# A change to a kernel

A Trainium2 kernel in Tile for eight cores. Each change is traced through the code before it is run; then its result is given, and at the end why.

## The inputs

From the reference program:

~~~python
kernel_name = 'mk_adaln_d1_jaxref_r4_47b42b'
~~~

The reference program's inputs, by name, type and shape, before any split over the cores:

~~~text
L0_attn_input_: bfloat16 [4, 512, 512]
L0_attn_in_proj_w: bfloat16 [3136, 512]
L0_attn_conv1d_weight: bfloat16 [2048, 1, 4]
L0_attn_conv1d_bias: bfloat16 [2048]
L0_attn_z_bias: bfloat16 [1024]
L0_attn_D: bfloat16 [64]
L0_attn_out_proj_w: bfloat16 [512, 1024]
L0_ffn_weight: bfloat16 [512, 512]
L0_ffn_bias: bfloat16 [512]
L0_c: bfloat16 [4, 512]
L0_wmod: bfloat16 [512, 3072]
~~~

## The kernel

This version passes the check below.

~~~python
import numpy as np
import ml_dtypes
import concourse.bass as bass
import concourse.tile as tile
from concourse import mybir
from concourse.libnrt import ArmIdentity
from concourse.kernels.custom_comms.operand import get_peer_info
F32 = mybir.dt.float32
BF = mybir.dt.bfloat16
AF = mybir.ActivationFunctionType
OP = mybir.AluOpType
ET = mybir.EngineType
NARMS = 128
BIG = 1.0e30
def input_shard_spec():
    ab = ("core_a", "core_b")
    return {
        "L0_attn_input_": (ab, None, None),
        "L0_c": (ab, None),
    }
I32 = mybir.dt.int32
def _consts():
    bf = ml_dtypes.bfloat16
    i = np.arange(128)
    same = (i[:, None] // 64) == (i[None, :] // 64)
    tri = ((i[:, None] <= i[None, :]) & same).astype(np.float32)
    striu = ((i[:, None] > i[None, :]) & same).astype(np.float32)
    ind = np.zeros((128, 2, 128), np.float32)
    ind[:64, 0, :] = 1.0
    ind[64:, 1, :] = 1.0
    f32c = np.concatenate([tri, striu, ind.reshape(128, 256)], axis=1)
    ohe = np.zeros((64, 4, 128), np.float32)
    for g in range(4):
        for m in range(128):
            ohe[(m // 16) * 4 + g, g, m] = -1.0
            ohe[32 + (m // 16) * 4 + g, g, m] = -1.0
    roh = np.zeros((16, 8, 64), np.float32)
    for r in range(16):
        roh[r, r % 8, :] = 1.0
    lc = np.zeros((68, 2, 64), np.float32)
    for k in range(64):
        lc[k, :, k + 1:] = 0.0
        for z in range(64):
            if z > k:
                lc[k, :, z] = -BIG
    for cp in range(2):
        for hl in range(2):
            lc[64 + cp * 2 + hl, cp, :] = -1.0
    roh = np.repeat(roh[:, :, None, :], 16, axis=2)
    return f32c.astype(bf), ohe.reshape(64, 512).astype(bf), roh.reshape(16, 8192).astype(bf), lc.reshape(68, 128).astype(bf)
def kernel(tc, ins, outs):
    nc = tc.nc
    x_d = ins["L0_attn_input_"]
    w_d = ins["L0_attn_in_proj_w"]
    cw_d = ins["L0_attn_conv1d_weight"]
    cb_d = ins["L0_attn_conv1d_bias"]
    zb_d = ins["L0_attn_z_bias"]
    D_d = ins["L0_attn_D"]
    wo_d = ins["L0_attn_out_proj_w"]
    wf_d = ins["L0_ffn_weight"]
    fb_d = ins["L0_ffn_bias"]
    c_d = ins["L0_c"]
    wm_d = ins["L0_wmod"]
    out_d = outs[0]
    f32c_np, ohe_np, roh_np, lc_np = _consts()
    f32c_d = nc.inline_tensor(f32c_np)
    ohe_d = nc.inline_tensor(ohe_np)
    roh_d = nc.inline_tensor(roh_np)
    lc_d = nc.inline_tensor(lc_np)
    scr = nc.dram_tensor("s_scr", (64, 512), BF)
    par_s = nc.sync.partition_id() % 2
    par_g = nc.gpsimd.partition_id() % 2
    par_p = nc.tensor.partition_id() % 2
    ds = bass.ds
    arms = [ArmIdentity(k, n=NARMS) for k in range(NARMS)]
    by_logical = {a.logical: a for a in arms}
    groups = [list(range(8))]
    def peer(arm, r):
        base = arm.logical - arm.logical % 8
        return get_peer_info(arm.pa, by_logical[base + r].pa)
    from contextlib import ExitStack
    with ExitStack() as es:
        sb = es.enter_context(tc.sbuf_pool(name="sb", bufs=1))
        wk = es.enter_context(tc.sbuf_pool(name="wk", bufs=2))
        ek = es.enter_context(tc.sbuf_pool(name="ek", bufs=3))
        el = es.enter_context(tc.sbuf_pool(name="el", bufs=8))
        ps = es.enter_context(tc.psum_pool(name="ps", bufs=8))
        rg = sb.tile([128, 2, 4, 128], BF, name="rg")
        fin = sb.tile([128, 8, 2, 512], BF, name="fin")
        cc = es.enter_context(tc.collective(replica_groups=groups, shared_outs=[rg[:], fin[:]], sems=5))
        es.enter_context(tc.manual_schedule(engines={ET.PE, ET.Activation, ET.DVE, ET.SP, ET.Pool}))
        def pf(name):
            return ps.tile([128, 512], F32, name=name, tag="b")
        def pb(name):
            return ps.tile([128, 1024], BF, name=name, tag="b")
        V, A, G = nc.vector, nc.scalar, nc.gpsimd
        x = sb.tile([128, 4, 512], BF, name="x", tag="m_x")
        x_v = x_d[0].rearrange("(t p) d -> p t d", p=128)
        cT = sb.tile([128, 4], BF, name="cT")
        A.dma_start(out=cT[:], in_=c_d[0].rearrange("(k p) -> p k", p=128))
        nc.sync.dma_start(out=x[:, 0:2], in_=x_v[:, 0:2])
        nc.sync.dma_start(out=x[:, 2:4], in_=x_v[:, 2:4])
        wn = sb.tile([128, 12, 512], BF, name="wn", tag="m_wn")
        wdt = sb.tile([32, 512], BF, name="wdt")
        def wload(dst, base, blocks, step):
            nc.sync.dma_start(
                out=dst,
                in_=w_d[ds(base + par_s * step, blocks * 128), :].rearrange("(b p) d -> p b d", p=128),
            )
        wm1 = sb.tile([128, 4, 1024], BF, name="wm1", tag="m_w1")
        wm_v = wm_d.rearrange("(k p) e -> p k e", p=128)
        nc.sync.dma_start(out=wm1[:, 0:2], in_=wm_v[:, 0:2, 0:1024])
        nc.sync.dma_start(out=wm1[:, 2:4], in_=wm_v[:, 2:4, 0:1024])
        wload(wn[:, 4:6, :], 1024, 2, 256)
        wload(wn[:, 6:8, :], 1536, 2, 256)
        nc.sync.dma_start(out=wdt[:], in_=w_d[ds(3072 + par_s * 32, 32), :])
        f32c = sb.tile([128, 512], BF, name="f32c")
        nc.sync.dma_start(out=f32c[:], in_=f32c_d[:, :])
        tri = f32c[:, 0:128]
        striu = f32c[:, 128:256]
        wload(wn[:, 0:4, :], 0, 4, 512)
        wload(wn[:, 8:12, :], 2048, 4, 512)
        R = sb.tile([84, 8, 16, 64], BF, name="R")
        L = sb.tile([84, 16, 128], BF, name="L")
        nc.sync.dma_start(out=R[68:84].rearrange("p h a s -> p (h a s)"), in_=roh_d[:, :])
        nc.sync.dma_start(out=L[0:68], in_=lc_d[:, :].unsqueeze(1).to_broadcast([68, 16, 128]))
        ohe_t = sb.tile([64, 4, 128], BF, name="ohe")
        nc.sync.dma_start(out=ohe_t[:].rearrange("p g m -> p (g m)"), in_=ohe_d[:, :])
        cw = sb.tile([128, 8, 4], BF, name="cw")
        cbt = sb.tile([128, 8], BF, name="cbt")
        zbt = sb.tile([128, 4], BF, name="zbt")
        ident = sb.tile([128, 128], BF, name="ident")
        G.memset(ident[:], 1.0)
        G.affine_select(out=ident[:], in_=ident[:], pattern=[[-1, 128]], compare_op=OP.is_equal,
                        fill=0.0, base=0, channel_multiplier=1)
        regions = ((0, 4, 0, 512), (4, 2, 1024, 256), (6, 2, 1536, 256))
        for (o, n, base, step) in regions:
            G.dma_start(out=cw[:, o:o + n, :],
                        in_=cw_d[ds(base + par_g * step, n * 128), 0, :].rearrange("(b p) k -> p b k", p=128))
        for (o, n, base, step) in regions:
            G.dma_start(out=cbt[:, o:o + n],
                        in_=cb_d[ds(base + par_g * step, n * 128)].rearrange("(b p) -> p b", p=128))
        G.dma_start(out=zbt[:], in_=zb_d[ds(par_g * 512, 512)].rearrange("(b p) -> p b", p=128))
        Db = sb.tile([128, 32], BF, name="Db")
        G.dma_start(out=Db[:], in_=D_d[ds(par_g * 32, 32)].partition_broadcast(128))
        fbt = sb.tile([128, 4], BF, name="fbt")
        G.dma_start(out=fbt[:], in_=fb_d[:].rearrange("(b p) -> p b", p=128))
        raw = sb.tile([128, 8, 515], BF, name="raw", tag="m_raw")
        G.memset(raw[:, :, 0:3], 0.0)
        dg = sb.tile([128, 32, 128], BF, name="dg")
        VCONV = (4, 6, 0)
        GCONV = ()
        for (o, n) in ((5, 1), (7, 1), (1, 3)):
            G.affine_select(
                out=dg[:, o * 4:(o + n) * 4, :],
                in_=cw[:, o:o + n, :].rearrange("p b k -> p (b k)").unsqueeze(2).to_broadcast([128, n * 4, 128]),
                pattern=[[0, n * 4], [-1, 128]], compare_op=OP.is_equal, fill=0.0, base=0,
                channel_multiplier=1,
            )
        cbf = sb.tile([128, 8], F32, name="cbf")
        G.tensor_copy(out=cbf[:], in_=cbt[:])
        cwf = sb.tile([128, 8, 4], F32, name="cwf")
        G.tensor_copy(out=cwf[:], in_=cw[:])
        half = sb.tile([128, 4], F32, name="half")
        G.memset(half[:], -0.5)
        zbf = sb.tile([128, 4], F32, name="zbf")
        G.tensor_copy(out=zbf[:], in_=zbt[:])
        for a in (0, 4):
            G.tensor_copy(out=R[0:64, a:a + 4].rearrange("k h a s -> k (h a) s"),
                          in_=ident[0:64, 0:64].unsqueeze(1).to_broadcast([64, 64, 64]))
        Xp = sb.tile([128, 4, 16, 64], BF, name="Xp")
        G.memset(Xp[:], 0.0)
        wmg = sb.tile([128, 4, 1024], BF, name="wmg")
        won = sb.tile([128, 2, 4, 512], BF, name="won")
        wo_v = wo_d.rearrange("(b p) e -> p b e", p=128)
        wfn = sb.tile([128, 4, 512], BF, name="wfn")
        xm = sb.tile([128, 2, 512], BF, name="xm")
        nc.sync.dma_start(out=wmg[:, :, 0:512], in_=wm_v[:, :, 1024:1536])
        nc.sync.dma_start(out=wmg[:, :, 512:1024], in_=wm_v[:, :, 2560:3072])
        nc.sync.dma_start(out=wfn[:], in_=wf_d.rearrange("(b p) e -> p b e", p=128))
        def late1():
            nc.sync.dma_start(out=won[:, 0], in_=wo_v[:, :, ds(par_s * 512, 512)])
        def late2():
            nc.sync.dma_start(out=won[:, 1], in_=wo_v[:, :, ds((1 - par_s) * 512, 512)])
            for r in range(2):
                nc.sync.dma_start(out=xm[:, r, :], in_=x_d[0, ds(r * 256 + par_s * 128, 128), :])
        scT = sb.tile([128, 4], BF, name="scT")
        A.activation(out=scT[:], in_=cT[:], func=AF.Silu)
        def rsqrt(mv, n, nm):
            y = sb.tile([128, n], F32, name="ry" + nm)
            m = sb.tile([128, n], F32, name="rm" + nm)
            V.tensor_scalar(out=m[:], in0=mv[:, :, 0], scalar1=-1.0, scalar2=None, op0=OP.mult)
            G.tensor_scalar(out=y[:], in0=mv[:, :, 1], scalar1=1e-5, scalar2=None, op0=OP.add)
            G.tensor_tensor(out=y[:], in0=y[:], in1=half[:, 0:n], op=OP.pow)
            G.tensor_tensor(out=m[:], in0=m[:], in1=y[:], op=OP.mult)
            return y, m
        def rsqrt_v(mv, n, nm):
            v, y, t, q, m = (sb.tile([128, n], F32, name=f"r{i}{nm}") for i in range(5))
            g = sb.tile([128, n], I32, name="rg" + nm)
            V.tensor_scalar(out=v[:], in0=mv[:, :, 1], scalar1=1e-5, scalar2=None, op0=OP.add)
            V.tensor_scalar(out=g[:], in0=v[:].bitcast(I32), scalar1=-0.5, scalar2=float(0x5F3759DF), op0=OP.mult, op1=OP.add)
            gf = g[:].bitcast(F32)
            V.tensor_tensor(out=t[:], in0=gf, in1=gf, op=OP.mult)
            V.tensor_tensor(out=t[:], in0=t[:], in1=v[:], op=OP.mult)
            V.tensor_scalar(out=q[:], in0=t[:], scalar1=0.375, scalar2=-1.25, op0=OP.mult, op1=OP.add)
            V.tensor_tensor(out=q[:], in0=q[:], in1=t[:], op=OP.mult)
            V.scalar_tensor_tensor(out=y[:], in0=q[:], scalar=1.875, in1=gf, op0=OP.add, op1=OP.mult)
            V.scalar_tensor_tensor(out=m[:], in0=mv[:, :, 0], scalar=-1.0, in1=y[:], op0=OP.mult, op1=OP.mult)
            return y, m
        def warm(n):
            junk = pf("junk")
            for _ in range(n):
                nc.tensor.matmul(junk[:, 0:128], lhsT=ident[:], rhs=ident[:], start=True, stop=True)
        st1 = sb.tile([128, 4, 6], F32, name="st1")
        mv1 = sb.tile([128, 4, 2], F32, name="mv1")
        for t in range(4):
            V.bn_stats(out=st1[:, t, :], in_=x[:, t, :])
        for t in range(4):
            V.bn_aggr(out=mv1[:, t, :], in_=st1[:, t, :])
        rs1, nm1 = rsqrt_v(mv1, 4, "a")
        xn = sb.tile([128, 4, 512], BF, name="xn", tag="m_xn")
        for t in (0, 1, 2):
            V.tensor_scalar(out=xn[:, t, :], in0=x[:, t, :], scalar1=mv1[:, t, 0:1], scalar2=rs1[:, t:t + 1],
                            op0=OP.subtract, op1=OP.mult)
        for t in (3,):
            A.activation(out=xn[:, t, :], in_=x[:, t, :], func=AF.Identity, scale=rs1[:, t:t + 1], bias=nm1[:, t:t + 1])
        def evac(eng, out, in_):
            if eng is A:
                A.copy(out=out, in_=in_)
            else:
                V.tensor_copy(out=out, in_=in_)
        WT = sb.tile([128, 4, 1536], BF, name="WT")
        wtd = sb.tile([128, 4, 32], BF, name="wtd")
        def wtrans(bp, eng):
            tps = pb("wtps")
            v = tps[:].rearrange("p (b k q) -> p b k q", b=2, k=4)
            for b2 in range(2):
                for k in range(4):
                    nc.tensor.transpose(v[:, b2, k, :], wn[:, bp * 2 + b2, k * 128:(k + 1) * 128], ident[:])
            if eng is None:
                return v
            evac(eng, WT[:, :, bp * 256:(bp + 1) * 256].rearrange("p k (b q) -> p b k q", b=2), v)
        def wdt_trans():
            tpd = pb("wtps")
            vd = tpd[:, 0:128].rearrange("p (k q) -> p k q", k=4)
            for k in range(4):
                nc.tensor.transpose(vd[:, k, :], wdt[:, k * 128:(k + 1) * 128], ident[0:32, 0:32])
            A.copy(out=wtd[:], in_=vd)
        mps = pf("mps")
        def mods1(ks):
            for k in ks:
                for j in range(8):
                    nc.tensor.matmul(mps[:, j:j + 1], lhsT=wm1[:, k, j * 128:(j + 1) * 128], rhs=scT[:, k:k + 1],
                                     start=(k == 0 and j == 0), stop=(k == 3), skip_group_check=True)
        warm(40)
        mods1((0, 1))
        warm(6)
        hv = []
        for tp in range(2):
            tps = pb("hps")
            v = tps[:].rearrange("p (t k q) -> p t k q", t=2, k=4)
            hv.append(v)
            for t2 in range(2):
                for k in range(4):
                    nc.tensor.transpose(v[:, t2, k, :], xn[:, tp * 2 + t2, k * 128:(k + 1) * 128], ident[:])
        mods1((2, 3))
        mod1 = sb.tile([128, 8], F32, name="mod1")
        V.tensor_copy(out=mod1[:, 0:4], in_=mps[:, 0:4])
        V.tensor_scalar(out=mod1[:, 4:8], in0=mps[:, 4:8], scalar1=1.0, scalar2=None, op0=OP.add)
        hT = sb.tile([128, 4, 512], BF, name="hT", tag="m_h")
        for k in range(4):
            for tp in range(2):
                o = hT[:, k, tp * 256:(tp + 1) * 256].rearrange("p (t q) -> p t q", t=2)
                if tp == 1 and k < 2:
                    A.activation(out=o, in_=hv[tp][:, :, k, :], func=AF.Identity, scale=mod1[:, 4 + k:5 + k],
                                 bias=mod1[:, k:k + 1])
                else:
                    V.tensor_scalar(out=o, in0=hv[tp][:, :, k, :], scalar1=mod1[:, 4 + k:5 + k],
                                    scalar2=mod1[:, k:k + 1], op0=OP.mult, op1=OP.add)
        wtrans(2, A)
        wdt_trans()
        wtrans(3, V)
        dt = sb.tile([128, 4, 32], F32, name="dt")
        dtf = dt[:].rearrange("p t h -> p (t h)")
        def dtcalc():
            dps = pf("dps")
            dpv = dps[:, 0:128].rearrange("p (t h) -> p t h", t=4)
            for t in range(4):
                for k in range(4):
                    nc.tensor.matmul(dpv[:, t, :], lhsT=hT[:, k, t * 128:(t + 1) * 128], rhs=wtd[:, k, :],
                                     start=(k == 0), stop=(k == 3))
            A.activation(out=dtf, in_=dps[:, 0:128], func=AF.Softplus)
        vacc = {}
        cv = sb.tile([128, 8, 512], BF, name="cv")
        zs = sb.tile([128, 4, 512], BF, name="zs")
        bs = cv[:, 4:6, :]
        cs = cv[:, 6:8, :]
        pj = {}
        def proj(e):
            pj[e] = p1 = pf("p1")
            for k in range(4):
                nc.tensor.matmul(p1[:], lhsT=WT[:, k, e * 128:(e + 1) * 128], rhs=hT[:, k, :], start=(k == 0), stop=(k == 3))
        def take(e):
            p1 = pj[e]
            if e >= 8:
                A.activation(out=zs[:, e - 8, :], in_=p1[:], func=AF.Silu, bias=zbf[:, e - 8:e - 7])
            elif e in VCONV:
                acc = ek.tile([128, 512], F32, name="acc")
                A.activation(out=acc[:], in_=p1[:], func=AF.Identity, scale=cwf[:, e, 3:4], bias=cbf[:, e:e + 1])
                vacc[e] = acc
            else:
                A.copy(out=raw[:, e, 3:515], in_=p1[:])
        def vconv(e):
            acc = vacc[e]
            for d in (1, 2, 3):
                V.scalar_tensor_tensor(out=acc[:, d:512], in0=pj[e][:, 0:512 - d], scalar=cwf[:, e, 3 - d:4 - d],
                                       in1=acc[:, d:512], op0=OP.mult, op1=OP.add)
        def conv(e):
            pj[e] = p2 = pf("p2")
            for k in range(4):
                nc.tensor.matmul(p2[:], lhsT=dg[:, e * 4 + k, :], rhs=raw[:, e, k:k + 512], start=(k == 0), stop=(k == 3))
        def silu(e):
            if e in vacc:
                A.activation(out=cv[:, e, :], in_=vacc[e][:], func=AF.Silu)
            else:
                A.activation(out=cv[:, e, :], in_=pj[e][:], func=AF.Silu, bias=cbf[:, e:e + 1])
        dt2 = sb.tile([128, 2, 4, 2, 8, 4], BF, name="dt2")
        ST = sb.tile([64, 512], BF, name="ST")
        dec = sb.tile([128, 2, 4, 2, 8], F32, name="dec")
        decs = sb.tile([128, 4, 32], BF, name="decs")
        rdt = sb.tile([128, 4, 32], F32, name="rdt")
        def dup():
            dv = dt[:].rearrange("p t (g h) -> p t h g", g=4)
            for a in range(2):
                V.tensor_copy(out=dt2[:, 0, :, a], in_=dv)
            for a in range(2):
                V.tensor_tensor(out=dt2[:, 1, :, a], in0=dv, in1=dt2[:, 0, :, a], op=OP.subtract)
        def cums():
            sps = pf("sps")
            for t in range(4):
                for z in range(2):
                    nc.tensor.matmul(sps[0:64, t * 128:(t + 1) * 128],
                                     lhsT=dt2[:, z, t].rearrange("p a h g -> p (a h g)"), rhs=tri,
                                     start=(z == 0), stop=(z == 1))
            V.tensor_copy(out=ST[:], in_=sps[0:64, :])
            V.tensor_tensor(out=ST[32:64, :], in0=sps[32:64, :], in1=ST[32:64, :], op=OP.subtract)
            nc.sync.dma_start(out=scr[:, :], in_=ST[:])
            late1()
            nc.sync.dma_start(out=L[68:84].rearrange("p a z -> p (a z)"),
                              in_=scr[:, :].rearrange("(a g) t -> a (g t)", g=4))
            for cp in range(2):
                nc.sync.dma_start(
                    out=R[64 + cp * 2:66 + cp * 2].rearrange("o h a s -> o (h a) s"),
                    in_=bass.AP(tensor=scr, offset=cp * 64, ap=[[16384, 2], [128, 128], [1, 64]]))
        tps_ = []
        def totals():
            tp_ = pf("tot")
            tps_.append(tp_)
            dtr = [dt2[:, z, :, 0].rearrange("p t h g -> p t g h") for z in range(2)]
            tv = tp_[:, 0:256].rearrange("p (c n) -> p c n", c=2)
            for cp in range(2):
                for z in range(2):
                    nc.tensor.matmul(tv[:, cp, :], lhsT=f32c[:, 256 + cp * 128:384 + cp * 128], rhs=dtr[z],
                                     start=(z == 0), stop=(z == 1))
            for z in range(2):
                nc.tensor.matmul(tp_[:, 256:384], lhsT=striu, rhs=dtr[z], start=(z == 0), stop=(z == 1))
            for g2 in range(2):
                for cp in range(2):
                    src = tv[g2 * 64:(g2 + 1) * 64, cp, :].rearrange("p (t a b h) -> p t a b h", t=4, a=2, b=2)
                    A.activation(out=dec[g2 * 64:(g2 + 1) * 64, cp], in_=src[:, :, :, g2, :], func=AF.Exp, scale=-1.0)
            A.activation(out=decs[:].rearrange("p t h -> p (t h)"), in_=tp_[:, 256:384], func=AF.Exp, scale=-1.0)
        def recip():
            V.reciprocal(out=rdt[:], in_=dt[:])
            V.tensor_tensor(out=rdt[:], in0=rdt[:], in1=Db[:].unsqueeze(1).to_broadcast([128, 4, 32]), op=OP.mult)
        E = sb.tile([128, 4, 512], BF, name="E", tag="m_xn")
        XX = sb.tile([128, 2, 4, 512], BF, name="XX", tag="m_wn")
        Xs = XX[:, 0]
        Xd = XX[:, 1]
        Bt = sb.tile([128, 4, 256], BF, name="Bt")
        def xb(t):
            xp = pb("xp")
            for j in range(6):
                nc.tensor.transpose(xp[:, j * 128:(j + 1) * 128], cv[:, j, t * 128:(t + 1) * 128], ident[:])
            xq = xp[:, 0:512].rearrange("p (h a q) -> p h a q", a=2, q=16)
            pq = Xp[:, t].rearrange("p h (b q) -> p h b q", q=16)[:, :, 0:4:3, :]
            V.tensor_copy(out=pq, in_=xq)
            V.tensor_copy(out=Bt[:, t, :], in_=xp[:, 512:768])
            V.tensor_tensor(out=Xs[:, t, :].rearrange("p (h a q) -> p h a q", a=2, q=16), in0=pq,
                            in1=decs[:, t, :].rearrange("p (h a) -> p h a", a=2).unsqueeze(3).to_broadcast([128, 16, 2, 16]),
                            op=OP.mult)
        def xd(t):
            pq = Xp[:, t].rearrange("p h (b q) -> p h b q", q=16)
            G.tensor_tensor(out=Xd[:, t, :].rearrange("p (h a q) -> p h a q", a=2, q=16), in0=pq[:, :, 0:4:3, :],
                            in1=rdt[:, t, :].rearrange("p (h a) -> p h a", a=2).unsqueeze(3).to_broadcast([128, 16, 2, 16]),
                            op=OP.mult)
        Gs = sb.tile([128, 4, 4, 64], BF, name="Gs")
        def gmat():
            gp = [pf("gp") for _ in range(2)]
            for t in range(4):
                for cp in range(2):
                    tk = slice(t * 128 + cp * 64, t * 128 + cp * 64 + 64)
                    for a in range(2):
                        for g2 in range(2):
                            o = (t * 2 + a) * 64
                            nc.tensor.matmul(gp[g2][cp * 64:(cp + 1) * 64, o:o + 64],
                                             lhsT=bs[g2 * 64:(g2 + 1) * 64, a, tk], rhs=cs[g2 * 64:(g2 + 1) * 64, a, tk],
                                             start=True, stop=True)
            for g2 in range(2):
                A.copy(out=Gs[:].rearrange("p t (a b) s -> p t a b s", b=2)[:, :, :, g2, :],
                       in_=gp[g2][:].rearrange("p (t a s) -> p t a s", t=4, a=2))
        def expand():
            for g in range(4):
                ep = pf("ep")
                nc.tensor.matmul(ep[:], lhsT=ohe_t[:, g, :], rhs=ST[:], start=True, stop=True)
                A.activation(out=E[:, g, :], in_=ep[:], func=AF.Exp)
        mod2 = sb.tile([128, 8], F32, name="mod2")
        gfb = sb.tile([128, 4], BF, name="gfb")
        am = sb.tile([128, 4], F32, name="am")
        agb = sb.tile([128, 4], F32, name="agb")
        bw = sb.tile([128, 4, 512], BF, name="bw", tag="m_x")
        WoT = sb.tile([128, 8, 512], BF, name="WoT", tag="m_w1")
        bwT = sb.tile([128, 4, 512], BF, name="bwT")
        gate = sb.tile([128, 8], F32, name="gate")
        sgn = sb.tile([128, 8], F32, name="sgn")
        def modsg():
            mg = pf("mg")
            for k in range(4):
                for j in range(8):
                    nc.tensor.matmul(mg[:, j:j + 1], lhsT=wmg[:, k, j * 128:(j + 1) * 128], rhs=scT[:, k:k + 1],
                                     start=(k == 0 and j == 0), stop=(k == 3), skip_group_check=True)
            V.tensor_copy(out=gate[:], in_=mg[:, 0:8])
            G.tensor_scalar(out=sgn[:], in0=gate[:], scalar1=0.0, scalar2=2.0, op0=OP.is_ge, op1=OP.mult)
            G.tensor_scalar(out=sgn[:], in0=sgn[:], scalar1=1.0, scalar2=None, op0=OP.subtract)
            G.tensor_tensor(out=gate[:], in0=gate[:], in1=sgn[:], op=OP.mult)
            G.tensor_scalar(out=gate[:], in0=gate[:], scalar1=0.25, scalar2=None, op0=OP.max)
            G.tensor_tensor(out=gate[:], in0=gate[:], in1=sgn[:], op=OP.mult)
            G.tensor_tensor(out=gfb[:], in0=gate[:, 4:8], in1=fbt[:], op=OP.mult)
        wm_ = []
        def late3():
            wmb = sb.tile([128, 4, 1024], BF, name="wmb", tag="m_raw")
            nc.sync.dma_start(out=wmb[:], in_=wm_v[:, :, 1536:2560])
            wm_.append(wmb)
        sbb = sb.tile([128, 4], BF, name="sbb")
        cst = sb.tile([128, 512], BF, name="cst")
        def modsb():
            wmb = wm_[0]
            mb = pf("mb")
            for k in range(4):
                for j in range(8):
                    nc.tensor.matmul(mb[:, j:j + 1], lhsT=wmb[:, k, j * 128:(j + 1) * 128], rhs=scT[:, k:k + 1],
                                     start=(k == 0 and j == 0), stop=(k == 3), skip_group_check=True)
            V.tensor_copy(out=sbb[:], in_=mb[:, 0:4])
            V.tensor_scalar(out=mod2[:, 4:8], in0=mb[:, 4:8], scalar1=1.0, scalar2=None, op0=OP.add)
        def fconst():
            cps = pf("cps")
            for k in range(4):
                nc.tensor.matmul(cps[:], lhsT=sbb[:, k:k + 1].to_broadcast([128, 128]), rhs=bwT[:, k, :],
                                 start=(k == 0), stop=False, skip_group_check=True)
            for b in range(4):
                nc.tensor.matmul(cps[:, b * 128:(b + 1) * 128], lhsT=gfb[:, b:b + 1].to_broadcast([128, 128]),
                                 rhs=ident[:], start=False, stop=(b == 3), skip_group_check=True)
            A.copy(out=cst[:], in_=cps[:])
            for k in range(4):
                V.tensor_scalar(out=bwT[:, k, :], in0=bwT[:, k, :], scalar1=mod2[:, 4 + k:5 + k], scalar2=None, op0=OP.mult)
        def wscale(i):
            for b in range(4):
                V.tensor_scalar(out=won[:, i, b, :], in0=won[:, i, b, :], scalar1=gate[:, b:b + 1], scalar2=None, op0=OP.mult)
        def absmean():
            V.tensor_reduce(out=am[:], in_=wfn[:], axis=mybir.AxisListType.X, op=OP.add, apply_absolute_value=True)
        def bscale():
            G.tensor_tensor(out=agb[:], in0=am[:], in1=gate[:, 4:8], op=OP.mult)
            G.tensor_scalar(out=agb[:], in0=agb[:], scalar1=1.0 / 256.0, scalar2=None, op0=OP.mult)
            V.tensor_scalar(out=bw[:], in0=wfn[:], scalar1=0.0, scalar2=0.5, op0=OP.is_ge, op1=OP.subtract)
        def bscale2():
            for b in range(4):
                V.tensor_scalar(out=bw[:, b, :], in0=bw[:, b, :], scalar1=agb[:, b:b + 1], scalar2=None, op0=OP.mult)
        def wo_trans(i, eng):
            tps = pb("wtps")
            v = tps[:].rearrange("p (j q) -> p j q", j=2)
            for j2 in range(2):
                j = i * 2 + j2
                for b in range(4):
                    nc.tensor.transpose(v[:, j2, b * 128:(b + 1) * 128],
                                        won[:, j // 4, b, (j % 4) * 128:(j % 4 + 1) * 128], ident[:])
            evac(eng, WoT[:, i * 2:i * 2 + 2, :], v)
        def bw_trans(i, eng):
            tps = pb("wtps")
            v = tps[:].rearrange("p (j q) -> p j q", j=2)
            for j2 in range(2):
                for b in range(4):
                    nc.tensor.transpose(v[:, j2, b * 128:(b + 1) * 128],
                                        bw[:, b, (i * 2 + j2) * 128:(i * 2 + j2 + 1) * 128], ident[:])
            evac(eng, bwT[:, i * 2:i * 2 + 2, :], v)
        gts = [sb.tile([128, 2, 4, 128], BF, name=f"gt{r}") for r in range(2)]
        oc = sb.tile([128, 2, 512], BF, name="oc")
        S = [sb.tile([128, 2, 128], BF, name=f"S{c}") for c in range(8)]
        G.memset(S[0][:], 0.0)
        Ms = {}
        NV = 3
        eLs = {}
        def delta(t):
            for g in range(4):
                dl = pf("dl")
                nc.tensor.matmul(dl[:], lhsT=L[:, g * 4 + t, :], rhs=R[:, :, g * 4 + t, :], start=True, stop=True)
                eL = eLs[t, g] = el.tile([128, 8, 64], BF, name="eL")
                A.activation(out=eL[:].rearrange("p h s -> p (h s)"), in_=dl[:], func=AF.Exp)
        def mmul(t):
            M = wk.tile([128, 4, 8, 64], BF, name="M")
            Ms[t] = M
            for g in range(4):
                V.tensor_tensor(out=M[:, g], in0=eLs[t, g][:],
                                in1=Gs[:, t, g, :].unsqueeze(1).to_broadcast([128, 8, 64]), op=OP.mult)
        sps_ = {}
        def states(c):
            t, cp = c // 2, c % 2
            sp = pf("sp")
            spv = sps_[c] = sp[:, 0:256].rearrange("p (a q) -> p a q", a=2)
            for g in range(4):
                g2, a = g % 2, g // 2
                nc.tensor.matmul(spv[g2 * 64:(g2 + 1) * 64, a, :],
                                 lhsT=Bt[cp * 64:(cp + 1) * 64, t, g * 64:(g + 1) * 64],
                                 rhs=Xs[cp * 64:(cp + 1) * 64, t, g * 128:(g + 1) * 128],
                                 start=True, stop=True)
            if c >= NV:
                se = sb.tile([128, 2, 128], F32, name=f"se{c}")
                A.copy(out=se[:], in_=spv)
                sps_[c] = se[:]
        def chain(c):
            t, cp = c // 2, c % 2
            tm = wk.tile([128, 2, 128], F32, name="tm")
            eng = V if c < NV else G
            eng.tensor_tensor(
                out=tm[:].rearrange("p a (h q) -> p (a h) q", q=16),
                in0=S[c][:].rearrange("p a (h q) -> p (a h) q", q=16),
                in1=dec[:, cp, t].rearrange("p a h -> p (a h)").unsqueeze(2).to_broadcast([128, 16, 16]),
                op=OP.mult)
            eng.tensor_tensor(out=S[c + 1][:], in0=tm[:], in1=sps_[c], op=OP.add)
        def outs_(t):
            M = Ms[t]
            yo = [pf("yo") for _ in range(2)]
            for cp in range(2):
                c = 2 * t + cp
                tk = slice(c * 64, c * 64 + 64)
                for g in range(4):
                    g2, a = g % 2, g // 2
                    o = (cp * 2 + a) * 64
                    nc.tensor.matmul(yo[g2][:, o:o + 64], lhsT=S[c][g2 * 64:(g2 + 1) * 64, a, :],
                                     rhs=cs[g2 * 64:(g2 + 1) * 64, a, tk], start=True, stop=True)
            yd = [pf("yd") for _ in range(2)]
            for cp in range(2):
                for g in range(4):
                    nc.tensor.matmul(yd[cp][:, g * 64:(g + 1) * 64], lhsT=Xd[:, t, g * 128:(g + 1) * 128],
                                     rhs=ident[:, cp * 64:(cp + 1) * 64], start=(g == 0), stop=False, skip_group_check=True)
            for g in range(4):
                for a in range(2):
                    for j in range(4):
                        h = g * 8 + j * 2 + a
                        for cp in range(2):
                            nc.tensor.matmul(
                                yd[cp][32 * j:32 * j + 32, g * 64:(g + 1) * 64],
                                lhsT=Xp[cp * 64:(cp + 1) * 64, t, h // 2, a * 32:a * 32 + 32],
                                rhs=M[cp * 64:(cp + 1) * 64, g, j * 2 + a, :],
                                start=False, stop=(g == 3 and a == 1), skip_group_check=True)
            t1 = wk.tile([128, 4, 2, 64], F32, name="t1")
            t2 = wk.tile([128, 4, 128], BF, name="t2")
            for g2 in range(2):
                V.tensor_tensor(
                    out=t1[:].rearrange("p (a b) c s -> p a b c s", b=2)[:, :, g2],
                    in0=yo[g2][:, 0:256].rearrange("p (c a s) -> p a c s", c=2, a=2),
                    in1=E[:, g2::2, t * 128:(t + 1) * 128].rearrange("p a (c s) -> p a c s", c=2),
                    op=OP.mult)
            for cp in range(2):
                V.tensor_tensor(out=t2[:, :, cp * 64:(cp + 1) * 64], in0=t1[:, :, cp, :],
                                in1=yd[cp][:, 0:256].rearrange("p (g s) -> p g s", g=4), op=OP.add)
            V.tensor_tensor(out=gts[t // 2][:, t % 2], in0=t2[:], in1=zs[:, :, t * 128:(t + 1) * 128], op=OP.mult)
        def exchange(r):
            for arm in tc.SwitchCoreId([ET.Pool], n=NARMS):
                me = arm.logical % 8
                p = peer(arm, me ^ 1)
                cc.remote_dma(rg[:, r], gts[r][:, 1 - me % 2], remote_sem=cc.sems[r],
                              pid=p.peer_pid, routing_id=p.peer_routing_id, dma_engine_mask=p.peer_dma_mask)
            cc.wait_inc(cc.sems[r], 16, acquire=[rg[:, r]])
        ops = {}
        HF = (slice(0, 256), slice(256, 512))
        def outproj(r, part):
            if part == 0:
                ops[r] = [pf("op") for _ in range(2)]
                for hf in range(2):
                    nc.tensor.matmul(ops[r][hf][:, 0:256], lhsT=ident[:], rhs=xm[:, r, HF[hf]], start=True, stop=False,
                                     skip_group_check=True)
                    for j in range(4):
                        nc.tensor.matmul(ops[r][hf][:, 0:256], lhsT=gts[r][:, ds(par_p, 1), j, :].rearrange("p a q -> p (a q)"),
                                         rhs=WoT[:, j, HF[hf]], start=False, stop=False, skip_group_check=True)
            else:
                for hf in range(2):
                    for j in range(4):
                        nc.tensor.matmul(ops[r][hf][:, 0:256], lhsT=rg[:, r, j, :], rhs=WoT[:, 4 + j, HF[hf]], start=False,
                                         stop=True, skip_group_check=True)
        eps = sb.tile([128, 1], F32, name="eps")
        sq = sb.tile([128, 1], F32, name="sq")
        G.memset(eps[:], 1e-5)
        tl = {}
        def presqrt():
            A.activation(out=sq[:], in_=eps[:], func=AF.Sqrt)
        def stats(r):
            st = sb.tile([128, 2, 6], F32, name=f"st2{r}")
            mv = sb.tile([128, 2], F32, name=f"mv2{r}")
            sd = sb.tile([128, 1], F32, name=f"sd{r}")
            rs = sb.tile([128, 1], F32, name=f"rs{r}")
            nm = sb.tile([128, 1], F32, name=f"nm{r}")
            dr = sb.tile([128, 128], BF, name=f"dr{r}")
            xc = wk.tile([128, 512], BF, name="xc")
            for hf in range(2):
                V.bn_stats(out=st[:, hf, :], in_=ops[r][hf][:, 0:256])
            V.bn_aggr(out=mv[:], in_=st[:])
            A.activation(out=sd[:], in_=mv[:, 1:2], func=AF.Sqrt, bias=eps[:])
            V.tensor_scalar(out=nm[:], in0=mv[:, 0:1], scalar1=-1.0, scalar2=None, op0=OP.mult)
            V.tensor_scalar(out=xc[:, 0:256], in0=ops[r][0][:, 0:256], scalar1=mv[:, 0:1], scalar2=None, op0=OP.subtract)
            A.activation(out=xc[:, 256:512], in_=ops[r][1][:, 0:256], func=AF.Identity, bias=nm[:])
            V.reciprocal(out=rs[:], in_=sd[:])
            V.tensor_scalar(out=dr[:], in0=ident[:], scalar1=rs[:], scalar2=None, op0=OP.mult)
            tl[r] = (xc, dr)
        def normT(r):
            xc, dr = tl[r]
            h2 = wk.tile([128, 4, 128], BF, name="h2")
            for hf in range(2):
                hp = pf("hp2")
                for k in range(2):
                    nc.tensor.matmul(hp[:, k * 128:(k + 1) * 128], lhsT=xc[:, (hf * 2 + k) * 128:(hf * 2 + k + 1) * 128],
                                     rhs=dr[:], start=True, stop=True)
                evac((V, A)[hf], h2[:, hf * 2:hf * 2 + 2].rearrange("p k q -> p (k q)"), hp[:, 0:256])
            tl[r] = h2
        def ffn_const(r):
            for hf in range(2):
                nc.tensor.matmul(ops[r][hf][:, 0:256], lhsT=ident[:], rhs=cst[:, HF[hf]], start=False, stop=False,
                                 skip_group_check=True)
        def ffn(r):
            h2 = tl[r]
            for hf in range(2):
                c0 = hf * 256
                op = ops[r][hf]
                for k in range(4):
                    nc.tensor.matmul(op[:, 0:256], lhsT=h2[:, k, :], rhs=bwT[:, k, HF[hf]], start=False,
                                     stop=True, skip_group_check=True)
                evac((V, A)[hf], oc[:, r, c0:c0 + 256], op[:, 0:256])
        out_v = out_d.rearrange("b (r q p) e -> r q p b e", r=2, q=2, p=128)
        def gather(r, n, c0, c1):
            for arm in tc.SwitchCoreId([ET.Pool, ET.SP], n=NARMS):
                me = arm.logical % 8
                if me == 0:
                    nc.sync.dma_start(out=out_v[r, 0, :, 0, c0:c1], in_=oc[:, r, c0:c1])
                    cc.wait_inc(cc.sems[n], 80, acquire=[fin[:, :, r, c0:c1]])
                    nc.sync.dma_start(out=out_v[r, 1, :, :, c0:c1], in_=fin[:, 1::2, r, c0:c1])
                    nc.sync.dma_start(out=out_v[r, 0, :, 1:4, c0:c1], in_=fin[:, 2::2, r, c0:c1])
                else:
                    p = peer(arm, 0)
                    cc.remote_dma(fin[:, me, r, c0:c1], oc[:, r, c0:c1], remote_sem=cc.sems[n],
                                  pid=p.peer_pid, routing_id=p.peer_routing_id, dma_engine_mask=p.peer_dma_mask)
        dtcalc()
        dup()
        proj(4)
        take(4)
        proj(5)
        cums()
        totals()
        vconv(4)
        take(5)
        late2()
        proj(6)
        take(6)
        wtrans(0, A)
        vconv(6)
        proj(7)
        take(7)
        wtrans(1, A)
        proj(0)
        take(0)
        expand()
        vconv(0)
        modsg()
        proj(1)
        take(1)
        proj(2)
        recip()
        take(2)
        delta(0)
        proj(3)
        take(3)
        wscale(0)
        absmean()
        bscale()
        conv(5)
        conv(7)
        silu(4)
        silu(6)
        silu(5)
        silu(7)
        conv(1)
        silu(0)
        gmat()
        conv(2)
        silu(1)
        wtrans(4, V)
        conv(3)
        late3()
        silu(2)
        mmul(0)
        proj(8)
        silu(3)
        take(8)
        wtrans(5, V)
        proj(9)
        take(9)
        xb(0)
        xd(0)
        xb(1)
        proj(10)
        take(10)
        states(0)
        chain(0)
        states(1)
        chain(1)
        xb(2)
        xd(1)
        proj(11)
        take(11)
        xb(3)
        delta(1)
        states(2)
        chain(2)
        outs_(0)
        states(3)
        states(4)
        chain(3)
        chain(4)
        xd(2)
        mmul(1)
        delta(2)
        states(5)
        states(6)
        chain(5)
        chain(6)
        xd(3)
        outs_(1)
        exchange(0)
        bscale2()
        wscale(1)
        mmul(2)
        delta(3)
        wo_trans(0, V)
        wo_trans(1, V)
        outs_(2)
        mmul(3)
        wo_trans(2, A)
        presqrt()
        wo_trans(3, A)
        bw_trans(0, A)
        outs_(3)
        exchange(1)
        bw_trans(1, A)
        modsb()
        outproj(0, 0)
        outproj(0, 1)
        stats(0)
        fconst()
        outproj(1, 0)
        normT(0)
        ffn_const(0)
        ffn(0)
        gather(0, 2, 0, 512)
        outproj(1, 1)
        stats(1)
        warm(8)
        normT(1)
        ffn_const(1)
        ffn(1)
        gather(1, 3, 0, 256)
        gather(1, 4, 256, 512)
~~~

## The check

Each version is built for the chip and then run in the instruction-level simulator with its race detector on. The run must end, and the outputs must be finite and agree with the reference within bounds. A version can fail by a data race, a semaphore race, a deadlock, NaN or inf, wrong values, a read of memory that it has not written, or a refusal by the build. The simulator fills memory that was never written with NaN and refuses most reads of bytes that still belong to an earlier tile. Tile gives a tile its slot at its first write; tiles of one tag take their slots in the order in which the code first writes them, while other ready work may be reordered; a deadlock over slots is found when the kernel is built. The race detector takes semaphore waits and drains, with what follows from them, as order. Queue order serves between TensorE's matmuls and transposes, except in the row-tile case below; on another engine it does not order a compute instruction's write after an earlier compute instruction's read, whatever the distance. It also counts as data races, when nothing orders them, two engines on one PSUM bank and 32-partition quadrant, reads included; two matmuls from different row tiles of one tiling mode into one bank and quadrant; and two Pool instructions in which different Q7 cores both read or both write the same 16 partitions, the cores being counted from each operand's start partition. A wait on an engine's compute instruction covers its earlier compute instructions. Most reads of SBUF or PSUM bytes last written under another tensor's name are refused, padding included.

## Change 1, to the kernel above

~~~diff
--- before.py
+++ after.py
@@ -169,8 +169,7 @@
             G.tensor_copy(out=R[0:64, a:a + 4].rearrange("k h a s -> k (h a) s"),
                           in_=ident[0:64, 0:64].unsqueeze(1).to_broadcast([64, 64, 64]))
         Xp = sb.tile([128, 4, 16, 64], BF, name="Xp")
-        G.memset(Xp[:], 0.0)
-        wmg = sb.tile([128, 4, 1024], BF, name="wmg")
+        wmg = sb.tile([128, 4, 1024], BF, name="wmg", tag="m_g")
         won = sb.tile([128, 2, 4, 512], BF, name="won")
         wo_v = wo_d.rearrange("(b p) e -> p b e", p=128)
         wfn = sb.tile([128, 4, 512], BF, name="wfn")
@@ -253,8 +252,14 @@
                     nc.tensor.matmul(mps[:, j:j + 1], lhsT=wm1[:, k, j * 128:(j + 1) * 128], rhs=scT[:, k:k + 1],
                                      start=(k == 0 and j == 0), stop=(k == 3), skip_group_check=True)
         warm(40)
+        jk = pf("junk")
+        nc.tensor.matmul(jk[0:64, 0:64], lhsT=ident[:, ds(par_p, 64)], rhs=ident[:, 0:64], start=True, stop=True)
         mods1((0, 1))
         warm(6)
+        def hot(n):
+            junk = pf("junk")
+            for _ in range(n):
+                nc.tensor.matmul(junk[:], lhsT=ident[:], rhs=WT[:, 0, 0:512], start=True, stop=True)
         hv = []
         for tp in range(2):
             tps = pb("hps")
@@ -369,11 +374,16 @@
                     src = tv[g2 * 64:(g2 + 1) * 64, cp, :].rearrange("p (t a b h) -> p t a b h", t=4, a=2, b=2)
                     A.activation(out=dec[g2 * 64:(g2 + 1) * 64, cp], in_=src[:, :, :, g2, :], func=AF.Exp, scale=-1.0)
             A.activation(out=decs[:].rearrange("p t h -> p (t h)"), in_=tp_[:, 256:384], func=AF.Exp, scale=-1.0)
+        dx = sb.tile([128, 4, 512], BF, name="dx")
+        def dexp():
+            G.memset(Xp[:], 0.0)
+            G.tensor_copy(out=dx[:].rearrange("p t (h q) -> p (t h) q", q=16),
+                          in_=decs[:].rearrange("p t h -> p (t h)").unsqueeze(2).to_broadcast([128, 128, 16]))
         def recip():
             V.reciprocal(out=rdt[:], in_=dt[:])
             V.tensor_tensor(out=rdt[:], in0=rdt[:], in1=Db[:].unsqueeze(1).to_broadcast([128, 4, 32]), op=OP.mult)
         E = sb.tile([128, 4, 512], BF, name="E", tag="m_xn")
-        XX = sb.tile([128, 2, 4, 512], BF, name="XX", tag="m_wn")
+        XX = sb.tile([128, 2, 4, 512], BF, name="XX", tag="m_g")
         Xs = XX[:, 0]
         Xd = XX[:, 1]
         Bt = sb.tile([128, 4, 256], BF, name="Bt")
@@ -386,8 +396,7 @@
             V.tensor_copy(out=pq, in_=xq)
             V.tensor_copy(out=Bt[:, t, :], in_=xp[:, 512:768])
             V.tensor_tensor(out=Xs[:, t, :].rearrange("p (h a q) -> p h a q", a=2, q=16), in0=pq,
-                            in1=decs[:, t, :].rearrange("p (h a) -> p h a", a=2).unsqueeze(3).to_broadcast([128, 16, 2, 16]),
-                            op=OP.mult)
+                            in1=dx[:, t, :].rearrange("p (h a q) -> p h a q", a=2, q=16), op=OP.mult)
         def xd(t):
             pq = Xp[:, t].rearrange("p h (b q) -> p h b q", q=16)
             G.tensor_tensor(out=Xd[:, t, :].rearrange("p (h a q) -> p h a q", a=2, q=16), in0=pq[:, :, 0:4:3, :],
@@ -419,7 +428,7 @@
         agb = sb.tile([128, 4], F32, name="agb")
         bw = sb.tile([128, 4, 512], BF, name="bw", tag="m_x")
         WoT = sb.tile([128, 8, 512], BF, name="WoT", tag="m_w1")
-        bwT = sb.tile([128, 4, 512], BF, name="bwT")
+        bwT = sb.tile([128, 4, 512], BF, name="bwT", tag="m_h")
         gate = sb.tile([128, 8], F32, name="gate")
         sgn = sb.tile([128, 8], F32, name="sgn")
         def modsg():
@@ -504,11 +513,13 @@
                 nc.tensor.matmul(dl[:], lhsT=L[:, g * 4 + t, :], rhs=R[:, :, g * 4 + t, :], start=True, stop=True)
                 eL = eLs[t, g] = el.tile([128, 8, 64], BF, name="eL")
                 A.activation(out=eL[:].rearrange("p h s -> p (h s)"), in_=dl[:], func=AF.Exp)
-        def mmul(t):
-            M = wk.tile([128, 4, 8, 64], BF, name="M")
-            Ms[t] = M
-            for g in range(4):
-                V.tensor_tensor(out=M[:, g], in0=eLs[t, g][:],
+        def mmul(t, gs=(0, 1, 2, 3)):
+            if t > 3:
+                return
+            if t not in Ms:
+                Ms[t] = wk.tile([128, 4, 8, 64], BF, name="M")
+            for g in gs:
+                V.tensor_tensor(out=Ms[t][:, g], in0=eLs[t, g][:],
                                 in1=Gs[:, t, g, :].unsqueeze(1).to_broadcast([128, 8, 64]), op=OP.mult)
         sps_ = {}
         def states(c):
@@ -535,6 +546,7 @@
                 in1=dec[:, cp, t].rearrange("p a h -> p (a h)").unsqueeze(2).to_broadcast([128, 16, 16]),
                 op=OP.mult)
             eng.tensor_tensor(out=S[c + 1][:], in0=tm[:], in1=sps_[c], op=OP.add)
+        yys = {}
         def outs_(t):
             M = Ms[t]
             yo = [pf("yo") for _ in range(2)]
@@ -561,6 +573,9 @@
                                 lhsT=Xp[cp * 64:(cp + 1) * 64, t, h // 2, a * 32:a * 32 + 32],
                                 rhs=M[cp * 64:(cp + 1) * 64, g, j * 2 + a, :],
                                 start=False, stop=(g == 3 and a == 1), skip_group_check=True)
+            yys[t] = yo, yd
+        def gates(t):
+            yo, yd = yys[t]
             t1 = wk.tile([128, 4, 2, 64], F32, name="t1")
             t2 = wk.tile([128, 4, 128], BF, name="t2")
             for g2 in range(2):
@@ -569,10 +584,13 @@
                     in0=yo[g2][:, 0:256].rearrange("p (c a s) -> p a c s", c=2, a=2),
                     in1=E[:, g2::2, t * 128:(t + 1) * 128].rearrange("p a (c s) -> p a c s", c=2),
                     op=OP.mult)
+            mmul(t + 1, (0, 1))
             for cp in range(2):
                 V.tensor_tensor(out=t2[:, :, cp * 64:(cp + 1) * 64], in0=t1[:, :, cp, :],
                                 in1=yd[cp][:, 0:256].rearrange("p (g s) -> p g s", g=4), op=OP.add)
+            mmul(t + 1, (2,))
             V.tensor_tensor(out=gts[t // 2][:, t % 2], in0=t2[:], in1=zs[:, :, t * 128:(t + 1) * 128], op=OP.mult)
+            mmul(t + 1, (3,))
         def exchange(r):
             for arm in tc.SwitchCoreId([ET.Pool], n=NARMS):
                 me = arm.logical % 8
@@ -678,6 +696,7 @@
         expand()
         vconv(0)
         modsg()
+        dexp()
         proj(1)
         take(1)
         proj(2)
@@ -689,6 +708,8 @@
         wscale(0)
         absmean()
         bscale()
+        wscale(1)
+        bscale2()
         conv(5)
         conv(7)
         silu(4)
@@ -697,44 +718,44 @@
         silu(7)
         conv(1)
         silu(0)
-        gmat()
         conv(2)
         silu(1)
-        wtrans(4, V)
         conv(3)
         late3()
+        gmat()
         silu(2)
+        wtrans(4, V)
         mmul(0)
         proj(8)
         silu(3)
         take(8)
+        xb(0)
+        xd(0)
+        xb(1)
+        states(0)
+        chain(0)
         wtrans(5, V)
         proj(9)
         take(9)
-        xb(0)
-        xd(0)
-        xb(1)
-        proj(10)
-        take(10)
-        states(0)
-        chain(0)
         states(1)
         chain(1)
         xb(2)
         xd(1)
+        proj(10)
+        take(10)
+        xb(3)
         proj(11)
         take(11)
-        xb(3)
-        delta(1)
         states(2)
         chain(2)
+        delta(1)
         outs_(0)
         states(3)
         states(4)
         chain(3)
         chain(4)
         xd(2)
-        mmul(1)
+        gates(0)
         delta(2)
         states(5)
         states(6)
@@ -742,20 +763,21 @@
         chain(6)
         xd(3)
         outs_(1)
+        gates(1)
         exchange(0)
-        bscale2()
-        wscale(1)
-        mmul(2)
+        wo_trans(0, A)
         delta(3)
-        wo_trans(0, V)
-        wo_trans(1, V)
+        wo_trans(1, A)
+        hot(2)
         outs_(2)
-        mmul(3)
+        gates(2)
         wo_trans(2, A)
         presqrt()
         wo_trans(3, A)
+        hot(2)
+        outs_(3)
         bw_trans(0, A)
-        outs_(3)
+        gates(3)
         exchange(1)
         bw_trans(1, A)
         modsb()
~~~

### Trace

1. The hunks, in order.
- `G.memset(Xp[:], 0.0)` leaves the setup, and `wmg` takes tag `m_g`.
- A one-shot matmul into `jk` (PSUM tag `b`) is added with `lhsT=ident[:, ds(par_p, 64)]`; `hot(n)` is defined, reading `WT[:, 0, 0:512]`.
- `dx` [128,4,512] BF and `dexp()` are added; `XX` moves from `m_wn` to `m_g`.
- `xb` multiplies by `dx` instead of a broadcast `decs`.
- `bwT` takes tag `m_h`, shared with `hT`.
- `mmul` takes a subset `gs` and returns for t > 3.
- `outs_` splits into `outs_` and `gates`, joined by `yys`; `gates(t)` interleaves `mmul(t + 1, ...)`.
- The main sequence is reordered: `dexp`, `wscale(1)`, `bscale2`, `gmat`, `wtrans(4/5)`, `xb`, `states`, `delta(1)`, `outs_(3)`, `hot`.

2. Does `Xp` get its zeros before use? `dexp()` is called after `modsg()`. The first other access is `V.tensor_copy(out=pq, in_=xq)` in `xb(0)`, much later in the code. `pq` takes blocks 0 and 3 of 4; blocks 1 and 2 keep the zeros that `outs_` reads through `a * 32:a * 32 + 32`. Pool writes before Vector in the code and Tile tracks that write after write. Closed.

3. `dx` shapes. `decs` flattens to 128 values and broadcasts over 16, giving [128,128,16]. `dx` as `p (t h) q` has 512/16 = 32 blocks per t, 128 in all; strides 512 and 16 merge because 32*16 = 512. In `xb`, element (h, a, q) lies at (2h + a)*16 + q, so it holds `decs[t, 2h + a]`, which is what the old broadcast gave. Both are BF, so the values are equal. `decs` is written by `totals()` before `dexp()`. Both new Pool operations are in SBUF, on 128 partitions from partition 0, so each core keeps to its own 16 partitions.

4. Tag `m_g`. `wmg` is 4*1024*2 = 8192 bytes; `XX` is 2*4*512*2 = 8192 bytes. `wmg` is first written by the SP DMAs, and its only reader is `modsg`. `XX` is first written in `xb(0)`, after `modsg`. Does `XX` leaving `m_wn` matter? `xb(0)` now precedes `wtrans(5, V)`, which still reads `wn[:, 10:12]`; under the old tag that would have been a slot cycle, and the new tag removes it.

5. Tag `m_h`. `hT` and `bwT` are both 4*512*2 = 4096 bytes. The last `hT` read is `proj(11)`; the first `bwT` write is `bw_trans(0, A)`, after `outs_(3)`. `dtcalc` is earlier still. No later reader of `hT` exists. Space: `dx` adds 4096 bytes and the sharing of `bwT` returns 4096, so the net is nil.

6. `jk`. `par_p` is 0 or 1, so the slice ends at 64 or 65 of 128. The operand is [128,64] BF at a byte offset of 0 or 2, which is element aligned. The moving operand is [128,64] and the output is [0:64, 0:64]. K is 128, so no partial row tile arises. `outproj` already uses a `ds(par_p, 1)` stationary operand. Nobody reads `jk`, just as nobody reads `junk`, so its slot frees after the matmul.

7. `hot`. `WT[:, :, 0:512]` comes from `wtrans(0)` and `wtrans(1)`, both long before. The output is 512 fp32, one bank. Two matmuls rewrite one bank in TensorE order, both from the full array. Closed.

8. PSUM slots, eight under tag `b`. Can the split of `outs_` hold too many?
- `outs_(0)` takes two `yo` and two `yd`; `states(3)` and `states(4)` take one each and free it through `A.copy` since c >= 3. That is at most six until `gates(0)`.
- `outs_(1)` and `outs_(2)` are followed at once by their `gates`.
- `outs_(3)` holds four plus one from `bw_trans(0, A)`, which is five.
- Around the moved `gmat`, conv 2 and conv 3 are live with two `gp`, then one `wtps` and one `p1`: six at the very most.

All stay below eight, so no slot is awaited by something that precedes its own release.

9. `M` and `eL`. Tag `M` has two slots: `gates(t)` writes M(t+1) while M(t) is read by `outs_(t)`, and M(t-1) was read by `outs_(t-1)`. Trips: `mmul(0)` alone; `gates(0)` builds M(1) after `delta(1)`; `gates(1)` builds M(2) after `delta(2)`; `gates(2)` builds M(3) after `delta(3)`; `gates(3)` meets `if t > 3: return`. In each gate groups 0,1 then 2 then 3 cover all four before the next `outs_`. `eL` has eight slots with four per delta. `delta(2)` comes after `gates(0)` has consumed the delta 1 tiles, so no cycle arises.

10. Moved readers.
- `gmat` reads `cv` 4 to 7, and the four silus precede it.
- `xb(0)` reads `cv` 0 to 5; `silu(3)` precedes it.
- `states(1)` uses t = 0; `states(2)` and `states(3)` use t = 1 after `xb(1)`; `states(4)`, `states(5)` follow `xb(2)`, and `states(6)` follows `xb(3)`.
- `outs_(0)` needs S[0], S[1], `chain(0)`; `outs_(1)` needs S[2], S[3] from chains 1 and 2; `outs_(2)` needs chains 3 and 4; `outs_(3)` needs chains 5 and 6. All precede.
- `xd(0..3)` each precede their `outs_`.
- `proj(8)`, `proj(9)` use WT block 4, loaded by `wtrans(4, V)`; `proj(10)`, `proj(11)` use block 5 after `wtrans(5, V)`.
- `gates(0)` reads `zs`, complete after `take(11)`.

11. `wscale(1)` and `bscale2()` move up. `won[:, 1]` comes from `late2()`, issued after `take(5)`; `gate` comes from `modsg`; `agb` from `bscale` just before. SP reaches `late2` after DMAs that, of Vector's work, wait only for the earlier `ST` copy and subtraction, so Vector cannot block its own producer. `late3` still follows `conv(3)`, the last reader of `raw`.

12. Exchanges. `exchange(0)` follows `gates(1)`, so `gts[0]` is whole; `exchange(1)` follows `gates(3)`. On Pool, `chain(6)` and `xd(3)` precede the first `cc.wait_inc`, so nothing a peer needs sits behind it. Semaphore numbers and counts are untouched.

13. PSUM conflicts. `gates` lets Vector read `yo` and `yd` later, while TensorE writes other tiles. The Trainium skill's PSUM page makes two engines on one bank and quadrant an error, but live tiles occupy separate banks here, and within a tile Tile orders the accesses. The row-tile patterns in `outs_` are unchanged.

14. No fault was found. The riskiest new access is the write of `XX` into the slot of `wmg`; it is closed by `modsg()` standing ahead of `xb(0)`, the only `wmg` reads being there. The forecast is a pass.

Verdict before the run: it passes the check (chance of passing: 90 in 100).

### Result

The version passed the check.

## Why change 1 passed

A near version deadlocked:

~~~text
concourse.bass_interp.DeadlockException: Deadlock detected!
Tile XX_372 (needed by I-724, InstTensorTensor from kernel.py::402) is waiting for a slot of tag 'm_wn' of pool 'sb' (bufs=1); all of that tag's slots are held by wn_131.
If the tiles on a line above must be live at the same time, raise bufs= for their tag or give some of them another tag.
Core 0, ins I-732, InstTensorCopy from kernel.py::396 deadlocked waiting for instruction I-723, InstTensorTensor from kernel.py::398 to start in instruction I-732
Core 0, ins I-733, InstTensorCopy from kernel.py::397 deadlocked waiting for instruction I-732, InstTensorCopy from kernel.py::396 to start in instruction I-733
[cut]
~~~

From that version to this one:

~~~diff
--- before.py
+++ after.py
@@ -170,5 +170,5 @@
                           in_=ident[0:64, 0:64].unsqueeze(1).to_broadcast([64, 64, 64]))
         Xp = sb.tile([128, 4, 16, 64], BF, name="Xp")
-        wmg = sb.tile([128, 4, 1024], BF, name="wmg")
+        wmg = sb.tile([128, 4, 1024], BF, name="wmg", tag="m_g")
         won = sb.tile([128, 2, 4, 512], BF, name="won")
         wo_v = wo_d.rearrange("(b p) e -> p b e", p=128)
@@ -384,5 +384,5 @@
             V.tensor_tensor(out=rdt[:], in0=rdt[:], in1=Db[:].unsqueeze(1).to_broadcast([128, 4, 32]), op=OP.mult)
         E = sb.tile([128, 4, 512], BF, name="E", tag="m_xn")
-        XX = sb.tile([128, 2, 4, 512], BF, name="XX", tag="m_wn")
+        XX = sb.tile([128, 2, 4, 512], BF, name="XX", tag="m_g")
         Xs = XX[:, 0]
         Xd = XX[:, 1]
~~~

Moving `xb(0)` ahead of `wtrans(5, V)` was the dangerous change. `wtrans(5, V)` holds the last reads of `wn`, its transposes of blocks 10 and 11, and `xb(0)` makes the first write of `XX`.

In the near version both tiles shared tag `m_wn` with one slot. The message says `XX_372` waits for a slot "held by wn_131", needed by I-724, the tensor-tensor in `xd(0)`; I-732 on Vector waits for I-723, which by its line is the `Xs` write in `xb(0)`. The printed part does not show TensorE's link. It is likely `states(0)`: it reads `Xs`, and it stands before `wtrans(5, V)` in a kernel whose PE order is fixed by `tc.manual_schedule`. So the slot's release lies behind a consumer of the tile that wants the slot.

The deciding rule comes from the checker's account and the message: a tile gets its slot at its first write, and here the earlier holder must be finished first. Tagging `wmg` and `XX` as `m_g` satisfies it. Both are 8192 bytes, and `wmg` is last read in `modsg()`, which precedes `xb(0)` and needs nothing from `XX`.

In the kernel before the change, `m_wn` was safe because `wtrans(5, V)` came before `xb(0)`.

The trace in hindsight. The forecast was right. Step 4 decided it: it noticed that `xb(0)` now precedes `wtrans(5, V)`, named the slot cycle that the old tag would make, and closed the new tag with `modsg()`. The near version's message bears that out.

Step 12 is false in "nothing a peer needs sits behind it": the sends of `exchange(1)` and of the gathers come after the first `cc.wait_inc` in the code. They are not held by that call itself, which by default executes nothing and holds no engine; accesses to `rg[:, r]` wait.

The pass settles the doubts over PSUM slots, the `M` and `eL` slots and the `bwT` sharing; the chip was not run.

To carry over. When a change moves the first write of a tile that shares a one-slot tag ahead of the earlier holder's last reader, check whether that reader sits, on its engine's fixed order, behind work that needs the new tile.
